# A change to a kernel

A Trainium2 kernel in raw Bass. Each change is traced through the code before it is run; then its result is given, and at the end why.

## The inputs

From the reference program:

~~~python
kernel_name = 'mk_early_fusion_d1_tok_img1024_r4_3ef7e2'
~~~

The reference program's inputs, by name, type and shape:

~~~text
x: float32 [4, 1, 512, 256]
txt: float32 [4, 32, 256]
L0_tok_w_qkv: float32 [768, 256]
L0_tok_b_qkv: float32 [768]
L0_tok_w_out: float32 [256, 256]
L0_tok_b_out: float32 [256]
L0_attn_W1: float32 [256, 768]
L0_attn_b1: float32 [768]
L0_attn_W2: float32 [256, 256]
L0_attn_b2: float32 [256]
L0_ffn_router_weight: float32 [32, 256]
L0_ffn_e_score_correction_bias: float32 [32]
L0_ffn_gate_up_proj: float32 [32, 256, 256]
L0_ffn_down_proj: float32 [32, 256, 128]
L0_ffn_shared_gate: float32 [512, 256]
L0_ffn_shared_up: float32 [512, 256]
L0_ffn_shared_down: float32 [256, 512]
~~~

## The kernel

This version passes the check below. Parts that the changes do not touch are left out, as marked.

~~~python
from contextlib import ExitStack
import concourse.bass as bass
from concourse import mybir
ALU = mybir.AluOpType
ACT = mybir.ActivationFunctionType
AX = mybir.AxisListType
F32 = mybir.dt.float32
BF16 = mybir.dt.bfloat16
I32 = mybir.dt.int32
U32 = mybir.dt.uint32
P = 128
NB, S_IMG, S_TXT, D = 4, 512, 32, 256
S_ALL = S_IMG + S_TXT
T_ALL = NB * S_ALL
NT = T_ALL // P
HEADS, HD = 16, 16
GROUPS, GH = 4, 4
KC = D // P
PARTS = 3
STACK = 6 * HD
E, TOPK, INTER, SHARED, CAP = 32, 8, 128, 512, 512
LIMIT, ROUTE_SCALE, LN_EPS = 7.0, 2.5, 1e-5
CT = CAP // P
SCALE = HD ** -0.5
class Turns:
    def __init__(self, banks, segments):
        self.place, self.per = {}, {}
        before = [0] * banks
        for segment, names in segments:
            count = [0] * banks
            for i, name in enumerate(names):
                bank = i % banks
                count[bank] += 1
                self.place[segment, name] = (bank, before[bank] + count[bank])
            self.per[segment] = count
            times = NB - 2 if segment == "middle" else 1
            before = [x + times * y for x, y in zip(before, count)]
    def of(self, segment, b, name):
        bank, n = self.place[segment, name]
        if segment == "middle":
            return bank, (b * self.per[segment][bank]) + (n - self.per[segment][bank])
        return bank, n
def attention_layer(nc, tag, causal, xT, w_qk, b_qk, w_v, b_v, w_o, b_o, consts, qk_dram, residual, txt, y_dram,
                    ynT_dram, yn_dram=None, router=None, odds_dram=None):
    S = S_ALL if causal else S_IMG
    TAIL = S - S_IMG
    KT = S_IMG // P
    VT = KT + (1 if causal else 0)
    R = STACK + 2
    G = GROUPS
    ORDER = (0, 2, 1, 3)
# ... lines 52 to 61 left out
    MU, SU = len(max_units), len(score_units)
    units_of = [[u for u, (j, _) in enumerate(score_units) if j == jj] for jj in range(KT)]
    NPROB = sum(len(us) for us in units_of)
    v_pairs = [(t, min(t + 2, VT)) for t in range(0, VT, 2)]
    def score_steps(g):
        out, at = [], 0
        for j in range(KT):
            ahead = min(SU, units_of[j][-1] + 3)
            out += [("s", g, u) for u in range(at, ahead)] + [("av", g, j)]
            at = max(at, ahead)
        out += [("s", g, u) for u in range(at, SU)]
        return out + ([("ot", g)] if TAIL else [])
    def output_steps():
        c = [("ct", i) for i in range(len(v_pairs))]
        p = [("cp", i) for i in range(len(v_pairs))]
        return [c[0], c[1], p[0]] + ([c[2], p[1], p[2]] if len(c) > 2 else [p[1]])
    def norm_steps():
        return [x for i in range(len(v_pairs)) for x in (("nm", i), ("nx", i))] + \
            ([("lg",)] if router is not None else []) + [("store_norm",)]
    def project_steps():
        return ([("qt",)] if TAIL else []) + [("qk", m) for m in range(4)]
    def turned(db, g):
        return [("on", db, g)] + ([("nt", db, g)] if TAIL else [])
    def body_steps(first, last):
        out = []
        for k in range(G):
# ... lines 88 to 91 left out
            def put(lo, hi, steps):
                at.extend((lo + (hi - lo) * (i + 0.5) / len(steps), x) for i, x in enumerate(steps))
# ... lines 94 to 121 left out
    MISC_KINDS = ("tr", "ot", "on", "nt", "qt", "qk", "v", "ct", "cp", "nx", "lg", "text")
# ... lines 123 to 125 left out
    with ctx:
        def sb(name, shape, dt):
            return ctx.enter_context(nc.sbuf_tensor(f"{tag}_{name}", shape, dt))
        def ps(name, shape, dt):
            return ctx.enter_context(nc.psum_tensor(f"{tag}_{name}", shape, dt))
        def sem(name):
            return ctx.enter_context(nc.semaphore(f"{tag}_{name}"))
# ... lines 133 to 181 left out
        s_const = sem("constants_loaded")
# ... lines 183 to 206 left out
        s_out = sem("rows_stored")
# ... lines 208 to 219 left out
        YN = 16 * (1 + (4 if yn_dram is not None else 0))
        CONSTS = 16 * (9 + (1 if router is not None else 0))
        MROW = 16 * (4 if TAIL else 2)
        NP_ = len(v_pairs)
# ... lines 224 to 234 left out
        def width(j):
            return S_IMG - (P * j if causal else 0)
# ... lines 237 to 607 left out
        def _(pool):
            pool.memset(v_ones[:], 1.0).then_inc(s_preset, 1)
            pool.memset(eps[:], LN_EPS).then_inc(s_set, 1)
            pool.memset(minus_half[:], -0.5).then_inc(s_set, 1)
            pool.sem_inc(s_yn_out, YN)
            for q in (*s_exp, s_o_read, *s_ms_read, s_base):
                pool.sem_inc(q, 1)
            pool.sem_inc(s_mx_free, 2)
            pool.sem_inc(s_av_done, KT)
            for q in (*s_mrow, s_out):
                pool.sem_inc(q, 16)
            pool.wait_ge(s_const, CONSTS)
            pool.wait_ge(s_set, 2)
            def handle(segment, b, x):
                if x[0] in ("cp", "text"):
                    lo, hi = v_pairs[x[1]] if x[0] == "cp" else (0, 1)
                    if x[0] == "cp":
                        pool.wait_ge(s_mv, (b - 1) * VT + (hi + YN0))
                    else:
                        pool.wait_ge(s_mv, 1)
                    nc.gpsimd.tensor_tensor(shifted[:, lo:hi], mean_var[:, lo:hi, 1], eps[:, 0:hi - lo], ALU.add
                                            ).then_inc(s_shift, 1)
                    if x[0] == "cp":
                        pool.wait_ge(s_shift, (b - 1) * NP_ + (x[1] + 1 + YN0))
                    else:
                        pool.wait_ge(s_shift, 1)
                    nc.gpsimd.tensor_tensor(rstd[:, lo:hi], shifted[:, lo:hi], minus_half[:, 0:hi - lo], ALU.pow
                                            ).then_inc(s_rstd, 1)
                elif x[0] == "qk":
                    step = x[1]
                    m = ORDER[step]
                    pool.wait_ge(s_high, b * 4 + (step + 5))
                    nc.gpsimd.tensor_tensor(qk_rest[:, m, :], qk_full[:, m, :], qk_part[:, m, 0, :],
                                            ALU.subtract).then_inc(s_rest, 1)
                    for ss in ((step - 1,) if step < 3 else (2, 3)):
                        if ss >= 0:
                            mm = ORDER[ss]
                            pool.wait_ge(s_mid, b * 4 + (ss + 5))
                            nc.gpsimd.tensor_tensor(qk_part[:, mm, 2, :], qk_rest[:, mm, :], qk_part[:, mm, 1, :],
                                                    ALU.subtract).then_inc(s_low, 1)
                elif x[0] == "load_res":
                    pool.wait_ge(s_out, (b - 1) * (16 * NP_) + 16)
                    pool.wait_ge(s_res, b * 32)
                    nc.gpsimd.tensor_tensor(base[:, 0:KT, :], res[:, 0:KT, :],
                                            bo[:, None, :].to_broadcast([P, KT, D]), ALU.add)
                    nc.gpsimd.tensor_tensor(base[0:TAIL, KT, :], res[0:TAIL, KT, :], bo[0:TAIL, :],
                                            ALU.add).then_inc(s_base, 1)
            run(pool, handle)
        @block.vector
        def _(dve):
# ... lines 658 to 663 left out
            def statistics(lo, hi, before):
                for t in range(lo, hi):
                    nc.vector.bn_stats(stats[:, t, :], y_rows[:, t, :]).then_inc(s_stats, 1)
                dve.wait_ge(s_stats, before + (hi - lo))
                dve.sem_inc(s_dve, 1)
                for t in range(lo, hi):
                    nc.vector.bn_aggr(mean_var[:, t, :], stats[:, t, :]).then_inc(s_mv, 1)
            def normalize(lo, hi):
                for t in range(lo, hi):
                    nc.vector.tensor_scalar(yn[:, t, :], y_rows[:, t, :], mean_var[:, t, 0:1], rstd[:, t:t + 1],
                                            ALU.subtract, ALU.mult).then_inc(s_yn, 1)
            def handle(segment, b, x):
# ... lines 676 to 679 left out
                if kind == "mx":
# ... lines 681 to 694 left out
                    if u == MU - 1:
# ... lines 696 to 698 left out
                        if TAIL:
                            nc.vector.tensor_tensor(neg_max_t[:, g % 2, 2:3], neg_max_t[:, g % 2, 0:1],
                                                    neg_max_t[:, g % 2, 1:2], ALU.min).then_inc(s_negt, 1)
                            dve.wait_ge(s_negt, b * G + (db * G + g + 1))
                            nc.vector.tensor_copy(max_part_t[:, g % 2, 0:1], neg_max_t[:, g % 2, 2:3]
# ... lines 704 to 710 left out
                elif kind in ("on", "nt"):
# ... lines 712 to 719 left out
                    nc.vector.tensor_tensor(
                        o_rows[r, lo:hi, 64 * g:64 * g + 64].rearrange("p t (h d) -> p t h d", h=GH), o[:, :, :, 0:HD],
                        o_inv[r, g, lo:hi, :, None].to_broadcast([r.stop, hi - lo, GH, HD]), ALU.mult).then_inc(read, 1)
                elif kind == "v":
                    lo, hi = v_pairs[x[1]]
# ... lines 725 to 733 left out
                elif kind == "cp":
                    lo, hi = v_pairs[x[1]]
                    dve.wait_ge(s_ms_ready[bank], n)
                    if lo == 0:
                        dve.wait_ge(s_out, (b - 1) * (16 * NP_) + 16)
                        if residual is not None:
                            dve.wait_ge(s_base, b + 1)
# ... lines 741 to 785 left out
def experts_layer(nc, h_dram, xnT_dram, xn_dram, odds_dram, slots_dram, w, out):
    ctx = ExitStack()
    with ctx:
        def sb(name, shape, dt, where=ctx):
            return where.enter_context(nc.sbuf_tensor(f"e_{name}", shape, dt))
        def sem(name):
            return ctx.enter_context(nc.semaphore(f"e_{name}"))
        idf = sb("ident", [P, P], F32)
        step_rows = sb("step_rows", [P, E + 1, 2, CT], F32)
        with ExitStack() as early:
            def se(name, shape, dt):
                return sb(name, shape, dt, early)
            h = se("h", [P, NT, D], F32)
            xT = se("xT", [P, KC, T_ALL], F32)
            bias = se("bias", [P, E], F32)
            before = se("before", [P, P], BF16)
            ones = se("ones", [P, P], BF16)
            iota_bf = se("iota_bf", [P, 32], BF16)
            token = se("token", [P, 1], F32)
            spare = se("spare", [P, E * CT], F32)
# ... lines 806 to 817 left out
            lo = se("lo", [P, NT, E], BF16)
            one_hi = se("one_hi", [P, NT, E, 32], BF16)
            lo_token = se("lo_token", [P, NT, E, 2, 16], BF16)
            parts = se("parts", [P, 8, 4, 2, 16], F32)
            table = se("table", [P, 8, 16], F32)
            rows = se("rows", [P, P], F32)
            s_gu = se("s_gu", [P, KC, 2 * SHARED], F32)
            s_down = se("s_down", [P, SHARED // P, D], F32)
            s_silu = se("s_silu", [P, 2, 512], F32)
            s_up = se("s_up", [P, 2, 512], F32)
            s_rows = se("s_rows", [P, 2, D], F32)
            s_h = se("s_h", [P, 2, SHARED // P, 512], F32)
            bank = [early.enter_context(nc.psum_tensor(f"e_t{i}", [P, 512], F32)) for i in range(4)]
            yb = [early.enter_context(nc.psum_tensor(f"e_y{i}", [P, 512], F32)) for i in range(2)]
            pr = early.enter_context(nc.psum_tensor("e_pr", [P, 512], F32))
            pt = early.enter_context(nc.psum_tensor("e_pt", [P, 512], F32))
            (s_in, s_x, s_x_rest, s_xn_out, s_const, s_shared, s_down_in, s_odds, s_v, s_chosen, s_pos, s_onehot, s_lo, s_tile, s_table, s_table_read, s_rows_out, s_rows_in,
             s_rows_turned, s_tab, s_gain, s_sgu, s_silu_done, s_hid, s_y, s_y_read, s_added, s_out, s_zero) = [
                sem(n) for n in (
                    "h_loaded", "xT_loaded", "xT_rest_loaded", "gains_stored", "router_constants", "shared_weights", "shared_down_loaded", "odds_loaded",
                    "vector_steps", "chosen_ready", "pos_ready", "onehot_ready", "low_onehot_ready",
                    "tile_numbers_ready", "table_ready", "table_read", "table_stored", "table_loaded",
                    "table_turned", "table_rows_ready", "gains_ready", "shared_gate_up", "shared_silu",
                    "shared_hidden", "shared_y", "shared_y_read", "shared_y_added", "rows_stored", "step_rows_zeroed")]
            block = early.enter_context(nc.Block())
            F = SHARED // P
            chunks = [(512 * c, min(512, T_ALL - 512 * c)) for c in range(-(-T_ALL // 512))]
            chunk_of = [range(lo // P, (lo + wd) // P) for lo, wd in chunks]
            @block.sync
            def _(sp):
                sp.dma_start(scores[:], odds_dram.rearrange("(n p) e -> p n e", p=P)).then_inc(s_odds, 16)
                sp.dma_start(bias[:], w["e_bias"]).then_inc(s_odds, 16)
                features = xnT_dram.rearrange("(c p) t -> p c t", p=P)
                sp.dma_start(s_gu[:], w["s_gu"]).then_inc(s_shared, 16)
                sp.dma_start(xT[:, :, 0:512], features[:, :, 0:512]).then_inc(s_x, 16)
                for dst, src in ((idf, w["ident_f"]), (before, w["before"]), (ones, w["ones_bf"]),
                                 (iota_bf, w["iota_bf"]), (token, w["token"]), (spare, w["spare"])):
                    sp.dma_start(dst[:], src).then_inc(s_const, 16)
                sp.dma_start(xT[:, :, 512:], features[:, :, 512:]).then_inc(s_x_rest, 16)
                sp.dma_start(s_down[:], w["s_down"]).then_inc(s_down_in, 16)
                rows_of = h_dram.rearrange("(n p) d -> p n d", p=P)
                sp.dma_start(h[:], rows_of).then_inc(s_in, 16)
                sp.wait_ge(s_in, 16)
                sp.dma_start(out[T_ALL:T_ALL + CAP, :].rearrange("(n p) d -> p n d", p=P), h[:, 0:CT]
                             ).then_inc(s_out, 16)
                by_row = xn_dram.rearrange("(n p) d -> p n d", p=P)
                sp.wait_ge(s_gain, 1)
                sp.dma_start(by_row[:, :, D:D + E], gain[:]).then_inc(s_xn_out, 16)
                out_rows = out[0:T_ALL, :].rearrange("(n p) d -> p n d", p=P)
                for c in range(3):
                    sp.wait_ge(s_added, 2 + chunk_of[c].stop)
                    sp.dma_start(out_rows[:, chunk_of[c].start:chunk_of[c].stop],
                                 h[:, chunk_of[c].start:chunk_of[c].stop]).then_inc(s_out, 16)
                sp.wait_ge(s_tab, 4)
                sp.dma_start(slots_dram.rearrange("(g p l) -> p g l", p=P, l=16), table[:]).then_inc(s_rows_out, 16)
                sp.wait_ge(s_rows_out, 16)
                sp.dma_start(rows[:], slots_dram.rearrange("(r s) -> r s", s=P)).then_inc(s_rows_in, 16)
                sp.wait_ge(s_added, 2 + NT)
                sp.dma_start(out_rows[:, chunk_of[3].start:NT], h[:, chunk_of[3].start:NT]).then_inc(s_out, 16)
                sp.wait_ge(s_xn_out, 16)
                sp.wait_ge(s_out, 16 * 5)
            @block.gpsimd
            def _(pool):
                pool.sem_inc(s_hid, 2)
                pool.sem_inc(s_y_read, 2)
                pool.sem_inc(s_added, 2)
                pool.wait_ge(s_out, 16)
                def hidden(c):
                    wd = chunks[c][1]
                    for f in range(F):
                        n = F * c + f
                        if f == 1 and c > 0:
                            add(c - 1)
                        pool.wait_ge(s_silu_done, n + 1)
                        nc.gpsimd.tensor_tensor(s_h[:, c % 2, f, 0:wd], s_silu[:, n % 2, 0:wd],
                                                s_up[:, n % 2, 0:wd], ALU.mult).then_inc(s_hid, 1)
                def add(c):
                    for t in chunk_of[c]:
                        pool.wait_ge(s_y_read, t + 3)
                        nc.gpsimd.tensor_tensor(h[:, t, :], h[:, t, :], s_rows[:, t % 2], ALU.add
                                                ).then_inc(s_added, 1)
                for c in range(len(chunks)):
                    hidden(c)
                add(len(chunks) - 1)
            @block.scalar
            def _(act):
                def silu(c):
                    wd = chunks[c][1]
                    for f in range(F):
                        n = F * c + f
                        act.wait_ge(s_sgu, n + 1)
                        act.wait_ge(s_hid, n + 1)
                        nc.scalar.activation(s_silu[:, n % 2, 0:wd], bank[2 * (n % 2)][:, 0:wd], ACT.Silu)
                        nc.scalar.copy(s_up[:, n % 2, 0:wd], bank[2 * (n % 2) + 1][:, 0:wd]).then_inc(s_silu_done, 1)
                        if f == 0 and c > 0:
                            results(c - 1)
                def results(c):
                    for t in chunk_of[c]:
                        act.wait_ge(s_y, t + 1)
                        act.wait_ge(s_added, t + 1)
                        nc.scalar.copy(s_rows[:, t % 2], yb[t % 2][:, 0:D]).then_inc(s_y_read, 1)
                silu(0)
                silu(1)
                act.wait_ge(s_lo, 1)
                for t in range(NT):
                    i = nc.scalar.activation(lo_token[:, t, :, 1, :], lo_token[:, t, :, 0, :], ACT.Copy, scale=float(t))
                i.then_inc(s_tile, 1)
                for c in range(2, len(chunks)):
                    silu(c)
                results(len(chunks) - 1)
            @block.tensor
            def _(pe):
                pe.wait_ge(s_x, 16)
                def gate_up(c):
                    at, wd = chunks[c]
                    for f in range(F):
                        n = F * c + f
                        pe.wait_ge(s_hid, n + 1)
                        for half in range(2):
                            for ch in range(KC):
                                mm = pe.matmul(bank[2 * (n % 2) + half][:, 0:wd],
                                               s_gu[:, ch, SHARED * half + P * f:SHARED * half + P * f + P],
                                               xT[:, ch, at:at + wd], start=(ch == 0), stop=(ch == KC - 1))
                        mm.then_inc(s_sgu, 1)
                        if f == 0 and c > 0:
                            down(c - 1)
                def down(c):
                    if c == 0:
                        pe.wait_ge(s_down_in, 16)
                    pe.wait_ge(s_hid, F * (c + 1) + 2)
                    for t in chunk_of[c]:
                        pe.wait_ge(s_y_read, t + 1)
                        o = P * t - chunks[c][0]
                        for f in range(F):
                            mm = pe.matmul(yb[t % 2][:, 0:D], s_h[:, c % 2, f, o:o + P], s_down[:, f, :],
                                           start=(f == 0), stop=(f == F - 1))
                        mm.then_inc(s_y, 1)
                pe.wait_ge(s_shared, 16)
                gate_up(0)
                pe.wait_ge(s_chosen, 1)
                pe.wait_ge(s_const, 16 * 6)
                pe.matmul(pt[:, 0:E], before[:, :], chosen_bf[:, 0, :], start=True, stop=True)
                pe.matmul(pr[:, :], before[:, :], chosen_bf[:, 1:NT, :].rearrange("p t e -> p (t e)"), start=True,
                          stop=False)
                for t in reversed(range(NT - 1)):
                    mm = pe.matmul(pr[:, E * t:].rearrange("p (t e) -> p t e", e=E), ones[:, :],
                                   chosen_bf[:, t, None, :].to_broadcast([P, NT - 1 - t, E]), start=False,
                                   stop=(t == 0), skip_group_check=(t > 0))
                mm.then_inc(s_pos, 1)
                pe.wait_ge(s_x_rest, 16)
                gate_up(1)
                gate_up(2)
                for part in range(2):
                    pe.wait_ge(s_onehot, 1) if part == 0 else pe.wait_ge(s_table_read, 1)
                    for g in range(4 * part, 4 * part + 4):
                        for t in range(NT):
                            mm = pe.matmul(pt[:, P * (g % 4):P * (g % 4) + P],
                                           one_hi[:, t, 4 * g:4 * g + 4, :].rearrange("p e a -> p (e a)"),
                                           lo_token[:, t, 4 * g:4 * g + 4, :, :].rearrange("p e k b -> p (e k b)"),
                                           start=(t == 0), stop=(t == NT - 1))
                    mm.then_inc(s_table, 1)
                gate_up(3)
                gate_up(4)
                down(4)
                pe.wait_ge(s_rows_in, 16)
                pe.transpose(bank[0][:, 0:P], rows[:, :], idf[:, :]).then_inc(s_rows_turned, 1)
            @block.vector
            def _(dve):
                nc.vector.memset(step_rows[:], 0.0).then_inc(s_zero, 1)
                steps = [0]
                def then(i):
                    steps[0] += 1
                    i.then_inc(s_v, 1)
                    dve.wait_ge(s_v, steps[0])
                v = nc.vector
                dve.wait_ge(s_odds, 32)
                then(v.tensor_scalar(scores[:], scores[:], 1.0, None, ALU.add))
                then(v.reciprocal(scores[:], scores[:]))
# ... lines 996 to 1001 left out
                then(i)
                v.tensor_tensor(chosen_bf[:], struck[:], ranked[:], ALU.not_equal).then_inc(s_chosen, 1)
                then(v.tensor_tensor(left[:], struck[:], ranked[:], ALU.is_equal))
                dve.wait_ge(s_chosen, 1)
                then(v.tensor_tensor(gain[:], scores[:], chosen_bf[:], ALU.mult))
                then(v.tensor_reduce(total[:], gain[:], AX.X, ALU.add))
# ... lines 1008 to 1010 left out
                v.tensor_tensor(gain[:], gain[:], total[:, :, None].to_broadcast([P, NT, E]), ALU.mult
                                ).then_inc(s_gain, 1)
                dve.wait_ge(s_const, 16 * 6)
                dve.wait_ge(s_pos, 1)
                v.scalar_tensor_tensor(pos_i[:, 0, :], left[:, 0, :], 4096.0, pt[:, 0:E], ALU.mult, ALU.add)
                then(v.scalar_tensor_tensor(pos_i[:, 1:NT, :], left[:, 1:NT, :], 4096.0,
# ... lines 1017 to 1021 left out
                v.tensor_tensor(lo_token[:, :, :, 0, :], lo[:, :, :, None].to_broadcast([P, NT, E, 16]),
                                iota_bf[:, None, None, 0:16].to_broadcast([P, NT, E, 16]), ALU.is_equal
                                ).then_inc(s_lo, 1)
                v.tensor_tensor(one_hi[:], hi[:, :, :, None].to_broadcast([P, NT, E, 32]),
                                iota_bf[:, None, None, :].to_broadcast([P, NT, E, 32]), ALU.is_equal)
                dve.wait_ge(s_tile, 1)
                v.tensor_scalar(lo_token[:, :, :, 0, :], lo_token[:, :, :, 0, :], token[:, 0:1], None, ALU.mult
                                ).then_inc(s_onehot, 1)
                for part in range(2):
                    dve.wait_ge(s_table, part + 1)
                    then(v.tensor_copy(parts[:, 4 * part:4 * part + 4],
                                       pt[:, :].rearrange("p (g e k b) -> p g e k b", g=4, e=4, k=2)))
                    dve.sem_inc(s_table_read, 1)
                for e in range(4):
                    r = slice(32 * e, 32 * e + 32)
                    v.scalar_tensor_tensor(table[r], parts[r, :, e, 1, :], float(P), parts[r, :, e, 0, :], ALU.mult,
                                           ALU.add).then_inc(s_tab, 1)
                dve.wait_ge(s_rows_turned, 1)
                dve.wait_ge(s_zero, 1)
                of_slot = bank[0][:, 0:P]
                by_expert = of_slot.rearrange("p (n c) -> p n c", c=CT)
# ... lines 1043 to 1048 left out
        ROW = D + E
        gate_up = sb("gate_up", [P, 2, KC, 2 * INTER], F32)
        down = sb("down", [P, 2, D], F32)
# ... lines 1052 to 1054 left out
        xgT = sb("xgT", [P, 2, KC, CAP], F32)
        g_lim = sb("g_lim", [P, 2, CAP], F32)
        u_lim = sb("u_lim", [P, 2, CAP], F32)
        silu = sb("silu", [P, 2, CAP], F32)
        hid = sb("hid", [P, 2, CAP], F32)
        y = sb("y", [P, 2, CT, D], F32)
        tp = ctx.enter_context(nc.psum_tensor("e_tp", [P, KC, 512], F32))
        gu = [ctx.enter_context(nc.psum_tensor(f"e_gu{i}", [P, 2, 512], F32)) for i in range(2)]
        yp = ctx.enter_context(nc.psum_tensor("e_yp", [P, 2, 512], F32))
        q_w = [sem(f"gate_up{k}_loaded") for k in range(2)]
        q_wd = [sem(f"down{k}_loaded") for k in range(2)]
        q_g = [sem(f"rows{k}_gathered") for k in range(2)]
        q_sc = sem("results_added")
        (q_now, q_pool, q_turned, q_xT, q_gain, q_gu, q_gl, q_ul, q_silu, q_hid, q_y, q_yr) = [
            sem(n) for n in ("step_rows_ready", "pool_waited", "rows_turned", "xT_taken",
                             "gains_taken", "gate_up_ready",
                             "gate_limited", "up_limited", "silu_ready", "hidden_ready", "y_ready", "y_weighed")]
        block = ctx.enter_context(nc.Block())
        HALF = E // 2
        @block.sync
        def _(sp):
            def load_gate_up(n, k):
                sp.dma_start(gate_up[:, k], w["gate_up"][bass.ds(n, 1)].rearrange("e p c o -> p (e c) o")
                             ).then_inc(q_w[k], 16)
            def load_down(n, k):
                sp.dma_start(down[:, k], w["down"][bass.ds(n, 1)].rearrange("e p o -> p (e o)")
                             ).then_inc(q_wd[k], 16)
            for k in range(2):
                load_gate_up(k, k)
                load_down(k, k)
            sp.wait_ge(q_gu, 2)
            load_gate_up(2, 0)
            with sp.Fori(0, HALF - 2) as i:
                sp.wait_ge(q_gu, 4 * i + 4)
                load_gate_up(2 * i + 3, 1)
                sp.wait_ge(q_y, 2 * i + 1)
                load_down(2 * i + 2, 0)
                sp.wait_ge(q_gu, 4 * i + 6)
                load_gate_up(2 * i + 4, 0)
                sp.wait_ge(q_y, 2 * i + 2)
                load_down(2 * i + 3, 1)
            sp.wait_ge(q_gu, 2 * (E - 2))
            load_gate_up(E - 1, 1)
            sp.wait_ge(q_y, E - 3)
            load_down(E - 2, 0)
            sp.wait_ge(q_y, E - 2)
            load_down(E - 1, 1)
        @block.gpsimd
        def _(pool):
            pool.sem_inc(q_xT, 1)
            pool.sem_inc(q_ul, 2)
            pool.sem_inc(q_yr, 1)
            def gather(k):
                for c in range(CT):
                    pool.indirect_dma_start(xg[:, k, c, :], None, xn_dram,
                                            bass.IndirectOffsetOnAxis(now[:, k, 0, c:c + 1], 0)
                                            ).then_inc(q_g[k], 16)
            def add(k):
                for c in range(CT):
                    pool.indirect_dma_start(out, bass.IndirectOffsetOnAxis(now[:, k, 1, c:c + 1], 0),
                                            y[:, 1 - k, c, :], None, compute_op=ALU.add).then_inc(q_sc, 16)
            def ready():
                pool.sem_inc(q_pool, 1)
            for k in range(2):
                pool.wait_ge(q_now, k + 1)
                gather(k)
            def step(i, k, rows=True, results=True, first=False):
                n = 2 * i + k
                pool.wait_ge(q_now, n + 3)
                if rows:
                    pool.wait_ge(q_gain, n + 1)
                    pool.wait_ge(q_turned, n + 1)
                    ready()
                    gather(k)
                if results:
                    pool.wait_ge(q_yr, n + 1)
                    if not first:
                        pool.wait_ge(q_sc, (16 * CT) * n - 16 * CT)
                    ready()
                    add(k)
            step(0, 0, results=False)
            step(0, 1, first=True)
            with pool.Fori(1, HALF - 1) as i:
                for k in range(2):
                    step(i, k)
            for k in range(2):
                step(HALF - 1, k, rows=False)
            step(HALF, 0, rows=False)
            pool.wait_ge(q_sc, 16 * CT * E)
        @block.tensor
        def _(pe):
            def turn(n, i, k):
                pe.wait_ge(q_g[k], 16 * CT * (i + 1))
                pe.wait_ge(q_xT, 2 * n + 1)
                for ch in range(KC):
                    for c in range(CT):
                        mm = pe.transpose(tp[:, ch, P * c:P * c + P], xg[:, k, c, P * ch:P * ch + P], idf[:, :])
                mm.then_inc(q_turned, 1)
            def compute(n, i, k):
                pe.wait_ge(q_w[k], 16 * (i + 1))
                pe.wait_ge(q_xT, 2 * n + 3)
                pe.wait_ge(q_ul, n + 1)
                for half in range(2):
                    for ch in range(KC):
                        mm = pe.matmul(gu[k][:, half, :], gate_up[:, k, ch, INTER * half:INTER * half + INTER],
                                       xgT[:, k, ch, :], start=(ch == 0), stop=(ch == KC - 1))
                    mm.then_inc(q_gu, 1)
            def finish(n, i, k):
                pe.wait_ge(q_wd[k], 16 * (i + 1))
                pe.wait_ge(q_hid, n + 1)
                pe.wait_ge(q_yr, n + 1)
                for c in range(CT):
                    mm = pe.matmul(yp[:, c // 2, D * (c % 2):D * (c % 2) + D], hid[:, k, P * c:P * c + P], down[:, k, :],
                                   start=True, stop=True)
                mm.then_inc(q_y, 1)
            turn(0, 0, 0)
            compute(0, 0, 0)
            turn(1, 0, 1)
            with pe.Fori(0, HALF - 1) as i:
                n = 2 * i
                compute(n + 1, i, 1)
                turn(n + 2, i + 1, 0)
                finish(n, i, 0)
                compute(n + 2, i + 1, 0)
                turn(n + 3, i + 1, 1)
                finish(n + 1, i, 1)
            compute(E - 1, HALF - 1, 1)
            finish(E - 2, HALF - 1, 0)
            finish(E - 1, HALF - 1, 1)
        @block.scalar
        def _(act):
            def take(n, k):
                act.wait_ge(q_turned, n + 1)
                for ch in range(KC):
                    nc.scalar.copy(xgT[:, k, ch, :], tp[:, ch, :]).then_inc(q_xT, 1)
            def gate(n, k):
                act.wait_ge(q_gl, n + 1)
                nc.scalar.activation(silu[:, k, :], g_lim[:, k, :], ACT.Silu).then_inc(q_silu, 1)
            def result(n, k, first=False):
                act.wait_ge(q_y, n + 1)
                act.wait_ge(q_gain, n + 1)
                if not first:
                    act.wait_ge(q_sc, (16 * CT) * n - 16 * CT)
                for c in range(CT):
                    a = nc.scalar.activation(y[:, k, c, :], yp[:, c // 2, D * (c % 2):D * (c % 2) + D], ACT.Copy,
                                             scale=gains[:, k, c:c + 1])
                a.then_inc(q_yr, 1)
            take(0, 0)
            gate(0, 0)
            take(1, 1)
            for k in range(2):
                gate(k + 1, 1 - k)
                take(k + 2, k)
                result(k, k, first=True)
            with act.Fori(1, HALF - 1) as i:
                for k in range(2):
                    gate(2 * i + (k + 1), 1 - k)
                    take(2 * i + (k + 2), k)
                    result(2 * i + k, k)
            gate(E - 1, 1)
            result(E - 2, 0)
            result(E - 1, 1)
        @block.vector
        def _(dve):
            v = nc.vector
            def stage(m, k, added=True):
                if added:
                    dve.wait_ge(q_sc, (16 * CT) * m - 2 * (16 * CT))
                v.tensor_scalar(now[:, k], step_rows[:, bass.ds(m, 1)].rearrange("p m a c -> p (m a) c"), 1.0, None,
                                ALU.mult).then_inc(q_now, 1)
            def take_gains(n, i, k):
                dve.wait_ge(q_g[k], 16 * CT * (i + 1))
                dve.wait_ge(q_yr, n)
                v.tensor_scalar(gains[:, k, :], xg[:, k, :, bass.ds(n + D, 1)].rearrange("p c g -> p (c g)"), 1.0,
                                None, ALU.mult).then_inc(q_gain, 1)
            def limit(n, k):
                dve.wait_ge(q_gu, 2 * n + 1)
                v.tensor_scalar(g_lim[:, k, :], gu[k][:, 0, :], LIMIT, None, ALU.min).then_inc(q_gl, 1)
                dve.wait_ge(q_gu, 2 * n + 2)
                v.tensor_scalar(u_lim[:, k, :], gu[k][:, 1, :], LIMIT, -LIMIT, ALU.min, ALU.max).then_inc(q_ul, 1)
            def hidden(n, k):
                dve.wait_ge(q_ul, n + 3)
                dve.wait_ge(q_silu, n + 1)
                v.tensor_tensor(hid[:, k, :], silu[:, k, :], u_lim[:, k, :], ALU.mult).then_inc(q_hid, 1)
            for k in range(2):
                v.tensor_scalar(now[:, k, 0, :], step_rows[:, E - 2 + k, 0, :], 1.0, None, ALU.mult
                                ).then_inc(q_now, 1)
            for k in range(2):
                dve.wait_ge(q_g[k], 16 * CT)
                v.tensor_scalar(gains[:, k, :], xg[:, k, :, D + k], 1.0, None, ALU.mult).then_inc(q_gain, 1)
                if k == 0:
                    stage(0, 0, added=False)
            limit(0, 0)
            hidden(0, 0)
            def step(i, k, added=True):
                n = 2 * i + k
                limit(n + 1, 1 - k)
                stage(n + 1, 1 - k, added)
                hidden(n + 1, 1 - k)
                take_gains(n + 2, i + 1, k)
            for k in range(2):
                step(0, k, added=False)
            with dve.Fori(1, HALF - 1) as i:
                for k in range(2):
                    step(i, k)
            limit(E - 1, 1)
            stage(E - 1, 1)
            hidden(E - 1, 1)
            stage(E, 0)
def expert_inputs(router_weight, e_bias, gate_up, down, shared_gate, shared_up, shared_down):
    import numpy as np
    return {
# ... lines 1267 to 1285 left out
ATTENTION = ("wqk", "bqk", "wv", "bv", "wo", "bo")
def early_fusion(nc, a, out):
    def scratch(name, shape, dt):
        return nc.dram_tensor(name, shape, dt, kind="Internal").ap()
# ... lines 1290 to 1303 left out
def kernel(x, txt, L0_tok_w_qkv, L0_tok_b_qkv, L0_tok_w_out, L0_tok_b_out, L0_attn_W1, L0_attn_b1, L0_attn_W2,
# ... lines 1305 to 1322 left out
    aps = {k: nc.dram_tensor("in_" + k, v.shape, mybir.dt.from_np(v.dtype), kind="ExternalInput").ap()
           for k, v in arrays.items()}
    out = nc.dram_tensor("out", [T_ALL + CAP, D], F32, kind="ExternalOutput").ap()
# ... lines 1326 to 1329 left out
~~~

## The check

Each version is built for the chip and then run in the instruction-level simulator with its race detector on. The run must end, and the outputs must be finite and agree with the reference within bounds. A version can fail by a data race, a semaphore race, a deadlock, NaN or inf, wrong values, a read of memory that it has not written, or a refusal by the build. The simulator fills memory that was never written with NaN and refuses most reads of bytes that still belong to an earlier tile.

## Change 1, to the kernel above

~~~diff
--- before.py
+++ after.py
@@ -21,6 +21,7 @@
 E, TOPK, INTER, SHARED, CAP = 32, 8, 128, 512, 512
 LIMIT, ROUTE_SCALE, LN_EPS = 7.0, 2.5, 1e-5
 CT = CAP // P
+LATER = 12
 SCALE = HD ** -0.5
 class Turns:
     def __init__(self, banks, segments):
@@ -792,11 +793,14 @@
             return ctx.enter_context(nc.semaphore(f"e_{name}"))
         idf = sb("ident", [P, P], F32)
         step_rows = sb("step_rows", [P, E + 1, 2, CT], F32)
+        xT = sb("xT", [P, KC, T_ALL], F32)
+        s_gu = sb("s_gu", [P, KC, 2 * SHARED], F32)
+        s_down = sb("s_down", [P, SHARED // P, D], F32)
+        FIRST = NT - LATER
         with ExitStack() as early:
             def se(name, shape, dt):
                 return sb(name, shape, dt, early)
             h = se("h", [P, NT, D], F32)
-            xT = se("xT", [P, KC, T_ALL], F32)
             bias = se("bias", [P, E], F32)
             before = se("before", [P, P], BF16)
             ones = se("ones", [P, P], BF16)
@@ -821,8 +825,6 @@
             parts = se("parts", [P, 8, 4, 2, 16], F32)
             table = se("table", [P, 8, 16], F32)
             rows = se("rows", [P, P], F32)
-            s_gu = se("s_gu", [P, KC, 2 * SHARED], F32)
-            s_down = se("s_down", [P, SHARED // P, D], F32)
             s_silu = se("s_silu", [P, 2, 512], F32)
             s_up = se("s_up", [P, 2, 512], F32)
             s_rows = se("s_rows", [P, 2, D], F32)
@@ -831,17 +833,17 @@
             yb = [early.enter_context(nc.psum_tensor(f"e_y{i}", [P, 512], F32)) for i in range(2)]
             pr = early.enter_context(nc.psum_tensor("e_pr", [P, 512], F32))
             pt = early.enter_context(nc.psum_tensor("e_pt", [P, 512], F32))
-            (s_in, s_x, s_x_rest, s_xn_out, s_const, s_shared, s_down_in, s_odds, s_v, s_chosen, s_pos, s_onehot, s_lo, s_tile, s_table, s_table_read, s_rows_out, s_rows_in,
+            (s_in, s_x, s_xn_out, s_const, s_shared, s_down_in, s_odds, s_v, s_chosen, s_pos, s_onehot, s_lo, s_tile, s_table, s_table_read, s_rows_out, s_rows_in,
              s_rows_turned, s_tab, s_gain, s_sgu, s_silu_done, s_hid, s_y, s_y_read, s_added, s_out, s_zero) = [
                 sem(n) for n in (
-                    "h_loaded", "xT_loaded", "xT_rest_loaded", "gains_stored", "router_constants", "shared_weights", "shared_down_loaded", "odds_loaded",
+                    "h_loaded", "xT_loaded", "gains_stored", "router_constants", "shared_weights", "shared_down_loaded", "odds_loaded",
                     "vector_steps", "chosen_ready", "pos_ready", "onehot_ready", "low_onehot_ready",
                     "tile_numbers_ready", "table_ready", "table_read", "table_stored", "table_loaded",
                     "table_turned", "table_rows_ready", "gains_ready", "shared_gate_up", "shared_silu",
                     "shared_hidden", "shared_y", "shared_y_read", "shared_y_added", "rows_stored", "step_rows_zeroed")]
             block = early.enter_context(nc.Block())
             F = SHARED // P
-            chunks = [(512 * c, min(512, T_ALL - 512 * c)) for c in range(-(-T_ALL // 512))]
+            chunks = [(512 * c, min(512, FIRST * P - 512 * c)) for c in range(-(-FIRST * P // 512))]
             chunk_of = [range(lo // P, (lo + wd) // P) for lo, wd in chunks]
             @block.sync
             def _(sp):
@@ -849,11 +851,11 @@
                 sp.dma_start(bias[:], w["e_bias"]).then_inc(s_odds, 16)
                 features = xnT_dram.rearrange("(c p) t -> p c t", p=P)
                 sp.dma_start(s_gu[:], w["s_gu"]).then_inc(s_shared, 16)
-                sp.dma_start(xT[:, :, 0:512], features[:, :, 0:512]).then_inc(s_x, 16)
+                sp.dma_start(xT[:, :, 0:FIRST * P], features[:, :, 0:FIRST * P]).then_inc(s_x, 16)
                 for dst, src in ((idf, w["ident_f"]), (before, w["before"]), (ones, w["ones_bf"]),
                                  (iota_bf, w["iota_bf"]), (token, w["token"]), (spare, w["spare"])):
                     sp.dma_start(dst[:], src).then_inc(s_const, 16)
-                sp.dma_start(xT[:, :, 512:], features[:, :, 512:]).then_inc(s_x_rest, 16)
+                sp.dma_start(xT[:, :, FIRST * P:], features[:, :, FIRST * P:]).then_inc(s_x, 16)
                 sp.dma_start(s_down[:], w["s_down"]).then_inc(s_down_in, 16)
                 rows_of = h_dram.rearrange("(n p) d -> p n d", p=P)
                 sp.dma_start(h[:], rows_of).then_inc(s_in, 16)
@@ -864,7 +866,8 @@
                 sp.wait_ge(s_gain, 1)
                 sp.dma_start(by_row[:, :, D:D + E], gain[:]).then_inc(s_xn_out, 16)
                 out_rows = out[0:T_ALL, :].rearrange("(n p) d -> p n d", p=P)
-                for c in range(3):
+                sp.dma_start(out_rows[:, FIRST:NT], h[:, FIRST:NT]).then_inc(s_out, 16)
+                for c in range(len(chunks)):
                     sp.wait_ge(s_added, 2 + chunk_of[c].stop)
                     sp.dma_start(out_rows[:, chunk_of[c].start:chunk_of[c].stop],
                                  h[:, chunk_of[c].start:chunk_of[c].stop]).then_inc(s_out, 16)
@@ -872,10 +875,9 @@
                 sp.dma_start(slots_dram.rearrange("(g p l) -> p g l", p=P, l=16), table[:]).then_inc(s_rows_out, 16)
                 sp.wait_ge(s_rows_out, 16)
                 sp.dma_start(rows[:], slots_dram.rearrange("(r s) -> r s", s=P)).then_inc(s_rows_in, 16)
-                sp.wait_ge(s_added, 2 + NT)
-                sp.dma_start(out_rows[:, chunk_of[3].start:NT], h[:, chunk_of[3].start:NT]).then_inc(s_out, 16)
                 sp.wait_ge(s_xn_out, 16)
-                sp.wait_ge(s_out, 16 * 5)
+                sp.wait_ge(s_x, 32)
+                sp.wait_ge(s_out, 16 * (2 + len(chunks)))
             @block.gpsimd
             def _(pool):
                 pool.sem_inc(s_hid, 2)
@@ -916,18 +918,15 @@
                         act.wait_ge(s_y, t + 1)
                         act.wait_ge(s_added, t + 1)
                         nc.scalar.copy(s_rows[:, t % 2], yb[t % 2][:, 0:D]).then_inc(s_y_read, 1)
-                silu(0)
-                silu(1)
+                for c in range(len(chunks)):
+                    silu(c)
+                results(len(chunks) - 1)
                 act.wait_ge(s_lo, 1)
                 for t in range(NT):
                     i = nc.scalar.activation(lo_token[:, t, :, 1, :], lo_token[:, t, :, 0, :], ACT.Copy, scale=float(t))
                 i.then_inc(s_tile, 1)
-                for c in range(2, len(chunks)):
-                    silu(c)
-                results(len(chunks) - 1)
             @block.tensor
             def _(pe):
-                pe.wait_ge(s_x, 16)
                 def gate_up(c):
                     at, wd = chunks[c]
                     for f in range(F):
@@ -952,8 +951,6 @@
                             mm = pe.matmul(yb[t % 2][:, 0:D], s_h[:, c % 2, f, o:o + P], s_down[:, f, :],
                                            start=(f == 0), stop=(f == F - 1))
                         mm.then_inc(s_y, 1)
-                pe.wait_ge(s_shared, 16)
-                gate_up(0)
                 pe.wait_ge(s_chosen, 1)
                 pe.wait_ge(s_const, 16 * 6)
                 pe.matmul(pt[:, 0:E], before[:, :], chosen_bf[:, 0, :], start=True, stop=True)
@@ -964,9 +961,11 @@
                                    chosen_bf[:, t, None, :].to_broadcast([P, NT - 1 - t, E]), start=False,
                                    stop=(t == 0), skip_group_check=(t > 0))
                 mm.then_inc(s_pos, 1)
-                pe.wait_ge(s_x_rest, 16)
-                gate_up(1)
-                gate_up(2)
+                pe.wait_ge(s_shared, 16)
+                pe.wait_ge(s_x, 32)
+                for c in range(len(chunks)):
+                    gate_up(c)
+                down(len(chunks) - 1)
                 for part in range(2):
                     pe.wait_ge(s_onehot, 1) if part == 0 else pe.wait_ge(s_table_read, 1)
                     for g in range(4 * part, 4 * part + 4):
@@ -976,9 +975,6 @@
                                            lo_token[:, t, 4 * g:4 * g + 4, :, :].rearrange("p e k b -> p (e k b)"),
                                            start=(t == 0), stop=(t == NT - 1))
                     mm.then_inc(s_table, 1)
-                gate_up(3)
-                gate_up(4)
-                down(4)
                 pe.wait_ge(s_rows_in, 16)
                 pe.transpose(bank[0][:, 0:P], rows[:, :], idf[:, :]).then_inc(s_rows_turned, 1)
             @block.vector
@@ -1058,6 +1054,9 @@
         silu = sb("silu", [P, 2, CAP], F32)
         hid = sb("hid", [P, 2, CAP], F32)
         y = sb("y", [P, 2, CT, D], F32)
+        s_silu = sb("s_silu2", [P, 512], F32)
+        s_h = sb("s_h2", [P, SHARED], F32)
+        s_rows = sb("s_rows2", [P, D], F32)
         tp = ctx.enter_context(nc.psum_tensor("e_tp", [P, KC, 512], F32))
         gu = [ctx.enter_context(nc.psum_tensor(f"e_gu{i}", [P, 2, 512], F32)) for i in range(2)]
         yp = ctx.enter_context(nc.psum_tensor("e_yp", [P, 2, 512], F32))
@@ -1065,6 +1064,9 @@
         q_wd = [sem(f"down{k}_loaded") for k in range(2)]
         q_g = [sem(f"rows{k}_gathered") for k in range(2)]
         q_sc = sem("results_added")
+        (q_sgu, q_ssilu, q_shid, q_sy, q_srows, q_sadd) = [
+            sem(n) for n in ("later_shared_gate_up", "later_shared_silu", "later_shared_hidden", "later_shared_y",
+                             "later_shared_rows", "later_shared_added")]
         (q_now, q_pool, q_turned, q_xT, q_gain, q_gu, q_gl, q_ul, q_silu, q_hid, q_y, q_yr) = [
             sem(n) for n in ("step_rows_ready", "pool_waited", "rows_turned", "xT_taken",
                              "gains_taken", "gate_up_ready",
@@ -1104,8 +1106,9 @@
             pool.sem_inc(q_xT, 1)
             pool.sem_inc(q_ul, 2)
             pool.sem_inc(q_yr, 1)
-            def gather(k):
-                for c in range(CT):
+            pool.sem_inc(q_srows, 1)
+            def gather(k, cs=range(CT)):
+                for c in cs:
                     pool.indirect_dma_start(xg[:, k, c, :], None, xn_dram,
                                             bass.IndirectOffsetOnAxis(now[:, k, 0, c:c + 1], 0)
                                             ).then_inc(q_g[k], 16)
@@ -1118,14 +1121,26 @@
             for k in range(2):
                 pool.wait_ge(q_now, k + 1)
                 gather(k)
-            def step(i, k, rows=True, results=True, first=False):
+            def add_shared(i):
+                pool.wait_ge(q_sc, (16 * CT) * (2 * i + 1))
+                pool.wait_ge(q_srows, i + 2)
+                ready()
+                pool.dma_start(out[bass.ds(i * P + FIRST * P, P), :], s_rows[:, :], accum_op=ALU.add
+                               ).then_inc(q_sadd, 16)
+            def step(i, k, rows=True, results=True, first=False, shared=False):
                 n = 2 * i + k
                 pool.wait_ge(q_now, n + 3)
                 if rows:
                     pool.wait_ge(q_gain, n + 1)
                     pool.wait_ge(q_turned, n + 1)
                     ready()
-                    gather(k)
+                    if shared:
+                        gather(k, range(CT // 2))
+                        add_shared(i - 1)
+                        gather(k, range(CT // 2, CT))
+                        pool.wait_ge(q_sadd, 16 * i)
+                    else:
+                        gather(k)
                 if results:
                     pool.wait_ge(q_yr, n + 1)
                     if not first:
@@ -1134,7 +1149,10 @@
                     add(k)
             step(0, 0, results=False)
             step(0, 1, first=True)
-            with pool.Fori(1, HALF - 1) as i:
+            with pool.Fori(1, LATER + 1) as i:
+                for k in range(2):
+                    step(i, k, shared=(k == 0))
+            with pool.Fori(LATER + 1, HALF - 1) as i:
                 for k in range(2):
                     step(i, k)
             for k in range(2):
@@ -1170,14 +1188,42 @@
             turn(0, 0, 0)
             compute(0, 0, 0)
             turn(1, 0, 1)
-            with pe.Fori(0, HALF - 1) as i:
+            def shared_gate_up(i):
+                pe.wait_ge(q_ul, 2 * i + 4)
+                for half in range(2):
+                    for f in range(SHARED // P):
+                        for ch in range(KC):
+                            mm = pe.matmul(gu[1][:, half, P * f:P * f + P],
+                                           s_gu[:, ch, SHARED * half + P * f:SHARED * half + P * f + P],
+                                           xT[:, ch, bass.ds(i * P + FIRST * P, P)], start=(ch == 0),
+                                           stop=(ch == KC - 1))
+                mm.then_inc(q_sgu, 1)
+            def shared_down(i):
+                pe.wait_ge(q_xT, 4 * i + 9)
+                pe.wait_ge(q_shid, i + 1)
+                for f in range(SHARED // P):
+                    mm = pe.matmul(tp[:, 0, 0:D], s_h[:, P * f:P * f + P], s_down[:, f, :], start=(f == 0),
+                                   stop=(f == SHARED // P - 1))
+                mm.then_inc(q_sy, 1)
+            def two_steps(i, shared):
                 n = 2 * i
                 compute(n + 1, i, 1)
+                if shared:
+                    pe.wait_ge(q_srows, i + 1)
                 turn(n + 2, i + 1, 0)
                 finish(n, i, 0)
                 compute(n + 2, i + 1, 0)
+                if shared:
+                    shared_gate_up(i)
                 turn(n + 3, i + 1, 1)
                 finish(n + 1, i, 1)
+                if shared:
+                    shared_down(i)
+            with pe.Fori(0, LATER) as i:
+                two_steps(i, True)
+            pe.wait_ge(q_srows, LATER + 1)
+            with pe.Fori(LATER, HALF - 1) as i:
+                two_steps(i, False)
             compute(E - 1, HALF - 1, 1)
             finish(E - 2, HALF - 1, 0)
             finish(E - 1, HALF - 1, 1)
@@ -1202,15 +1248,20 @@
             take(0, 0)
             gate(0, 0)
             take(1, 1)
-            for k in range(2):
-                gate(k + 1, 1 - k)
-                take(k + 2, k)
-                result(k, k, first=True)
-            with act.Fori(1, HALF - 1) as i:
+            def two_steps(i, shared, first=False):
                 for k in range(2):
-                    gate(2 * i + (k + 1), 1 - k)
-                    take(2 * i + (k + 2), k)
-                    result(2 * i + k, k)
+                    n = 2 * i + k
+                    gate(n + 1, 1 - k)
+                    if shared and k == 1:
+                        act.wait_ge(q_sgu, i + 1)
+                        nc.scalar.activation(s_silu[:, :], gu[1][:, 0, :], ACT.Silu).then_inc(q_ssilu, 1)
+                    take(n + 2, k)
+                    result(n, k, first)
+            two_steps(0, True, first=True)
+            with act.Fori(1, LATER) as i:
+                two_steps(i, True)
+            with act.Fori(LATER, HALF - 1) as i:
+                two_steps(i, False)
             gate(E - 1, 1)
             result(E - 2, 0)
             result(E - 1, 1)
@@ -1246,17 +1297,26 @@
                     stage(0, 0, added=False)
             limit(0, 0)
             hidden(0, 0)
-            def step(i, k, added=True):
-                n = 2 * i + k
-                limit(n + 1, 1 - k)
-                stage(n + 1, 1 - k, added)
-                hidden(n + 1, 1 - k)
-                take_gains(n + 2, i + 1, k)
-            for k in range(2):
-                step(0, k, added=False)
-            with dve.Fori(1, HALF - 1) as i:
+            def two_steps(i, shared, first=False):
                 for k in range(2):
-                    step(i, k)
+                    n = 2 * i + k
+                    limit(n + 1, 1 - k)
+                    stage(n + 1, 1 - k, added=not first)
+                    hidden(n + 1, 1 - k)
+                    if shared and k == 1:
+                        dve.wait_ge(q_ssilu, i + 1)
+                        v.tensor_tensor(s_h[:, :], s_silu[:, :], gu[1][:, 1, :], ALU.mult).then_inc(q_shid, 1)
+                    take_gains(n + 2, i + 1, k)
+                if shared:
+                    dve.wait_ge(q_sy, i + 1)
+                    if not first:
+                        dve.wait_ge(q_sadd, 16 * i)
+                    v.tensor_scalar(s_rows[:, :], tp[:, 0, 0:D], 1.0, None, ALU.mult).then_inc(q_srows, 1)
+            two_steps(0, True, first=True)
+            with dve.Fori(1, LATER) as i:
+                two_steps(i, True)
+            with dve.Fori(LATER, HALF - 1) as i:
+                two_steps(i, False)
             limit(E - 1, 1)
             stage(E - 1, 1)
             hidden(E - 1, 1)
~~~

### Trace

1. Hunks in order.
 - `LATER = 12` is new.
 - `xT`, `s_gu`, `s_down` move to the outer stack; `FIRST = NT - LATER`.
 - `s_x_rest` goes and both xT loads count on `s_x`; `chunks` covers `FIRST * P` tokens.
 - Sync: a new store `out_rows[:, FIRST:NT]` on `s_out`, a loop over `len(chunks)` stores, the old tail store gone, final waits `s_x` 32 and `s_out` 16*(2+len).
 - Scalar and tensor: the shared work is reordered in the early block.
 - Late block: new SBUF `s_silu2`, `s_h2`, `s_rows2`; six semaphores; pool `add_shared` between half gathers; PE `shared_gate_up` into `gu[1]` and `shared_down` into `tp[:, 0, 0:D]`; ACT silu from `gu[1][:, 0]`; DVE product and `s_rows` copy.

2. Shapes. T_ALL = 4*544 = 2176 and NT = 17, so FIRST = 5 and FIRST*P = 640. `chunks` = (0,512), (512,128); `chunk_of` = 0..3 and 4. The late rows are `i * P + 640` for i = 0..11, ending at 2176. Every token tile gets its shared result exactly once. The new persistent tensors take 17408 + 8192 + 4096 bytes per partition. They were already in the early total, and the late phase has far smaller tensors. PSUM in the late phase stays at 2 + 4 + 2 banks.

3. Early PE. Are the loads awaited? `pe.wait_ge(s_shared, 16)` and `pe.wait_ge(s_x, 32)` stand before `gate_up(0)`. Exactly two DMAs feed `s_x`, so 32 is the full sum. `down(0)` is called from `gate_up(1)` at f = 0 and waits for `s_down_in`. `down(1)` follows. The position matmuls still wait for `s_chosen` and all six constants. These close.

4. Early ACT and pool. ACT: silu(0), silu(1) with results(0) inside, results(1), then `s_lo`. PE runs down(1) before waiting for `s_onehot`, and from PE DVE needs only `s_pos` to reach `s_lo`. Pool does hidden(0), hidden(1) with add(0), add(1). There is no cycle. `s_added` reaches 2+5 = 7, which the second store waits for.

5. Early `s_out`. Its increments are the padding store from `h[:, 0:CT]`, the new store `h[:, FIRST:NT]`, and two chunk stores; the final wait 64 equals four DMAs. There is one more wait: `pool.wait_ge(s_out, 16)`. Its job is to keep pool's `h[:, t, :]` writes for t = 0..3 behind the padding store's reads of those tiles.
 In the old code the next increment of `s_out` came after `sp.wait_ge(s_added, 2 + chunk_of[c].stop)`. For c = 0 that needs four pool adds, so it could only come after pool had passed its wait. Does anything similar hold the new store?

6. Before the new store SP executes `wait_ge(s_in, 16)`, the padding store, `wait_ge(s_gain, 1)`, the gain store and then the new store. `s_gain` comes from DVE, whose chain up to there needs `s_odds`, `s_v` and `s_chosen`; none of them depends on pool or on `s_out`. So SP may issue the new store with the padding store still in flight and pool still at its wait for 16.
 Both are then open with up to 16 increments each on one semaphore. The Trainium skill's page on DMA says a semaphore counts engines that finish independently, that completion is not FIFO per issuing queue, and that two DMAs in flight on one semaphore can fill each other's count. A sum of 16 can therefore come partly from the new store while the padding store is still reading `h[:, 0:4]`. The wait can be met by different increments. No printed line closes this.

7. Is the new store's own data safe? Pool writes only tiles 0..4 of `h`, the store reads 5..16, and `s_in` was awaited. `out` rows 640..2175 are complete by the final wait of 64, before the late block accumulates onto them.

8. Late PE and `gu[1]`. `shared_gate_up(i)` waits for `q_ul` 2i+4: 2 preset plus limits 0..2i+1, so DVE has read both halves. The next writer of `gu[1]`, `compute(2i+3)`, comes after `shared_down(i)`, which waits for `q_shid` i+1. That follows DVE's read of half 1 and, through `q_ssilu`, ACT's read of half 0. It holds.

9. `tp`. `shared_down(i)` waits for `q_xT` 4i+9 = 1 + 2*(2i+4), so take(2i+3) is done. The next `turn` waits for `q_srows` i+2, after DVE read it. At i = 0 `q_srows` 1 is pool's preset; DVE's first increment needs `q_sy` from later PE work. At i = 12 the explicit `LATER + 1` wait covers it.

10. Late pool. step(1,0) calls add_shared(0): `q_sc` 64, the one add issued so far, and `q_srows` 2. In general `q_sc` 64*(2i-1) at step(i,0) is every add issued so far. Then `q_sadd` 16*i is awaited before the next add, so the accumulates into `out` do not overlap. The last trip is i = 12, for add_shared(11). DVE waits for `q_sadd` 16*i before rewriting `s_rows`. The accumulating DMA is on the pool queue, as that page requires.

11. Deadlock at trip 0: PE needs gather of expert 3 for turn(3), issued in step(0,1), which depends on turn(1), stage and result(0) but on no shared result. ACT waits for `q_sgu` 1 after gate(2), and PE reaches it after compute(2), fed by take(2). DVE waits for `q_ssilu` after hidden(2). Middle trip i = 5: pool holds half of gather 12 until `q_srows` 7, which needs only turn(13-2 = 11) and earlier. No cycle appears.

12. Buffers `s_h` and `s_silu`: the next writes follow `q_sgu` i+1, which PE issues after shared_down(i-1), itself after `q_shid`. All ordered.

13. Weighing: the late block looks consistent. The left-out helpers do not bear on step 6. The fault is the shared `s_out` count: the pool wait for 16 is no longer separated from a second DMA's increments. The semaphore ambiguity would be reported ahead of the derived overlap on `h`. A semaphore race is the forecast.

Verdict before the run: it fails with a semaphore race (chance of passing: 17 in 100).

### Result

The version failed with a semaphore race.

~~~text
SemaphoreRace: Pool (I-9245) waits for semaphore $228 e_rows_stored >= 16, which can be met by SP (I-9224) (incremented it to 16) and also by SP (I-9227) (incremented it to 32): on hardware the wait may pass after either.
~~~

## Trying a fix

Step 6 found it: Pool (I-9245) is the wait for `e_rows_stored >= 16`, SP (I-9224) the padding store and SP (I-9227) the added `FIRST:NT` store. The repair tried here orders the second store's increments after the first store's 16: SP waits for that count.

~~~diff
--- before.py
+++ after.py
@@ -867,4 +867,5 @@
                 sp.dma_start(by_row[:, :, D:D + E], gain[:]).then_inc(s_xn_out, 16)
                 out_rows = out[0:T_ALL, :].rearrange("(n p) d -> p n d", p=P)
+                sp.wait_ge(s_out, 16)
                 sp.dma_start(out_rows[:, FIRST:NT], h[:, FIRST:NT]).then_inc(s_out, 16)
                 for c in range(len(chunks)):
~~~

With one DMA open on `s_out` before SP's wait, 16 can only mean the padding store; the new store's increments follow it. Chunk stores still follow pool adds, and the total stays 64. The padding store needs only `s_in`, so no deadlock arises. The larger risk is a late-block fault hidden by the early stop; the traced handshakes of `q_srows`, `q_sadd`, `gu[1]` and `tp` look ordered. Chance of passing: 86 in 100.

The patched version passed the check.

The pass confirms that the added wait removes the report, with the late block unchanged; the patched version was not run on a chip. It cures the fault: the new store cannot raise `s_out` before the padding store's 16 has arrived. It gives up the overlap of those two stores, but the gain store stands before the wait and keeps its overlap. The printed lines show no second wait to mend.

## Why change 1 failed

A wait on a part of a semaphore's total stands for the DMA increments it is meant to count only if any further increment is ordered after the wait, or after the increments that it counted. A final wait for the whole sum, here 64, says nothing about that.

In the kernel before the change, `sp.wait_ge(s_added, 2 + chunk_of[c].stop)` stood before the next `s_out` store, and only Pool's adds after its wait could meet it.

A chip would be exposed too (not run). The Trainium skill's DMA page says that the 16 engines finish independently and that two DMAs in flight on one semaphore can fill each other's count. Pool could then overwrite `h` rows still being read for the padding rows. That harms the rows past `T_ALL`; whether the left-out code keeps them is not shown.

The trace in hindsight. Step 6 decided it, with step 5 supplying what the old code had there.

Step 10's counts hold: `add_shared(0)` runs in `step(1, 0)`, after `step(0, 1)` issued one `add`, of 4 DMAs at 16, which is 64; the code's `(16 * CT) * (2 * i + 1)` with argument i - 1 gives the general 64*(2i-1).

Step 11 is false in "until `q_srows` 7". At trip 5 Pool calls `add_shared(4)`, whose `pool.wait_ge(q_srows, i + 2)` asks for 6: the preset 1 and DVE's trips 0 to 4. That needs turns up to 11, as the step says. A wait for 7 would need DVE's trip 5, and so `turn(13)`, which PE issues after `turn(12)`, while Pool still held half of gather 12: a deadlock. The gather for expert 3 needs less than that step lists for `step(0, 1)`: the `q_yr` wait that follows `result(0)` stands after `gather(1)`, before `add`.

The patched version keeps the late block unchanged, and its pass shows that the checker finds no fault in the code that steps 8 to 12 trace. Step 4's DVE claim and step 6's account of DVE's chain rest partly on left-out vector lines, some of which stand before `s_gain`; the report settles that nothing there orders the new store after Pool's wait.

To carry over. When a change moves or adds a DMA, or any other increment, on a semaphore that some engine waits on part-way, check that the later increment is ordered after that wait, or after the increments that the wait counts. A correct final total does not show this.
